# Per-batch channel mix, dense layer with routed low-rank update, residual

A Trainium2 kernel in raw Bass, and a series of changes to it. Each change is traced through the code, then its result is given.

Sixteen groups of four batches pass through the kernel, each as 128 rows. Per group the tensor engine mixes `x_sb` with a block-diagonal `w_bd` into `h_ps`, then multiplies the result by `wag` (dense, low-rank and gate columns together), with both operands split into high and low f32r parts, into a head bank and a tail bank of `acc`. The scalar engine makes the high parts, fills `w_bd` and runs the exponentials; the vector engine makes the low parts, picks the rank, weighs it and adds `x`; gpsimd gathers weights and sync moves the loads and stores. Many of the per-group buffers alternate over two or four copies by group number. Five programs, one per engine, are ordered by counting semaphores; all but gpsimd's run a prologue, a `Fori` loop of four slots and an epilogue.

## The reference

~~~python
import numpy as np
import jax
import jax.numpy as jnp
def _softmax(x, axis=-1):
    return jax.nn.softmax(x, axis=axis)
def _gelu(x):
    return jax.nn.gelu(x, approximate=True)
def _silu(x):
    return jax.nn.silu(x)
def _sigmoid(x):
    return jax.nn.sigmoid(x)
def _layernorm(x, axis=-1, eps=1e-05):
    m = jnp.mean(x, axis=axis, keepdims=True)
    v = jnp.var(x, axis=axis, keepdims=True)
    return (x - m) / jnp.sqrt(v + eps)
def _scatter_add(tgt, idx, src, axis=0):
    return tgt.at[idx].add(src)
def _segment_sum(src, seg, n):
    return jax.ops.segment_sum(src, seg, n)
kernel_name = 'mk_adaln_ffn_d1_seqx_r8_664633'
def setup_inputs(seed: int=0):
    np.random.seed(seed)
    _w = jnp.asarray
    def _rec_inputs():
        import jax
        import jax.numpy as jnp
        _rk = jax.random.key(seed)
        x = -7.109e-05 + 0.9999 * jax.random.normal(jax.random.fold_in(_rk, 1), (64, 32, 512), jnp.float32)
        _lenS = 32 - jax.random.randint(jax.random.fold_in(_rk, 7), (64,), 0, max(1, 32 // 4) + 1, jnp.int32)
        _lenS2 = 32 - jax.random.randint(jax.random.fold_in(_rk, 8), (64,), 0, max(1, 32 // 4) + 1, jnp.int32)
        itok_B_0_30 = jax.random.randint(jax.random.fold_in(_rk, 11), (64,), 0, 31, jnp.int32)
        return (x, itok_B_0_30)
    x, itok_B_0_30 = _rec_inputs()
    def _L0_cond_setup():
        import jax, jax.numpy as jnp
        import numpy as np
        B, C, D, T, S = (64, 32, 32, 512, 32)
        key = jax.random.key(seed)
        k1, k2, k3 = jax.random.split(key, 3)
        x = jax.random.normal(k1, (B, C, T), dtype=jnp.float32)
        subjects = jax.random.randint(k2, (B,), 0, S, dtype=jnp.int64)
        weights = jax.random.normal(k3, (S, C, D), dtype=jnp.float32) * (1.0 / np.sqrt(C))
        return {'x': x, 'subjects': subjects, 'weights': weights}
    _L0_cond_all = _L0_cond_setup()
    _L0_cond_in = {k: v for k, v in _L0_cond_all.items() if k in ('weights',)}
    del _L0_cond_all
    def _L0_ffn_setup():
        import jax, jax.numpy as jnp
        import numpy as np
        RANKS = (8, 16, 32, 64)
        TOPK = 1
        SCALING = 1.0 / 4
        key = jax.random.key(seed)
        ks = jax.random.split(key, 7)
        D_IN, D_OUT, MAX_R, N_RANKS = (512, 512, 64, len(RANKS))
        B_, S_ = (4, 256)
        return {'hidden_states': jax.random.normal(ks[0], (B_, S_, D_IN), jnp.float32), 'W': jax.random.normal(ks[1], (D_OUT, D_IN), jnp.float32) * 0.02, 'b': jax.random.normal(ks[2], (D_OUT,), jnp.float32) * 0.02, 'A': jax.random.normal(ks[3], (MAX_R, D_IN), jnp.float32) * 0.02, 'B': jnp.zeros((D_OUT, MAX_R), jnp.float32) + jax.random.normal(ks[4], (D_OUT, MAX_R), jnp.float32) * 0.02, 'gate_w': jax.random.normal(ks[5], (N_RANKS, D_IN), jnp.float32) * 0.02, 'gate_b': jax.random.normal(ks[6], (N_RANKS,), jnp.float32) * 0.02}
    _L0_ffn_all = _L0_ffn_setup()
    _L0_ffn_in = {k: v for k, v in _L0_ffn_all.items() if k in ('W', 'b', 'A', 'B', 'gate_w', 'gate_b')}
    del _L0_ffn_all
    return {'x': x, 'itok_B_0_30': itok_B_0_30, 'L0_cond_weights': _L0_cond_in['weights'], 'L0_ffn_W': _L0_ffn_in['W'], 'L0_ffn_b': _L0_ffn_in['b'], 'L0_ffn_A': _L0_ffn_in['A'], 'L0_ffn_B': _L0_ffn_in['B'], 'L0_ffn_gate_w': _L0_ffn_in['gate_w'], 'L0_ffn_gate_b': _L0_ffn_in['gate_b']}
def reference(x, itok_B_0_30, L0_cond_weights, L0_ffn_W, L0_ffn_b, L0_ffn_A, L0_ffn_B, L0_ffn_gate_w, L0_ffn_gate_b):
    import jax
    import jax.numpy as jnp
    def _L0_cond_ref(x, subjects, weights):
        import jax, jax.numpy as jnp
        import numpy as np
        B, C, D, T, S = (64, 32, 32, 512, 32)
        w = weights[subjects]
        return jnp.einsum('bct,bcd->bdt', x, w)
    def _L0_ffn_ref(hidden_states, W, b, A, B, gate_w, gate_b):
        import jax, jax.numpy as jnp
        import numpy as np
        RANKS = (8, 16, 32, 64)
        TOPK = 1
        SCALING = 1.0 / 4
        bsz, seq, d_in = hidden_states.shape
        out = jnp.einsum('bsd,od->bso', hidden_states, W) + b
        x = hidden_states.reshape(-1, d_in)
        scores = x @ gate_w.T + gate_b
        probs = jax.nn.softmax(scores, axis=-1)
        routing_weights, selected = jax.lax.top_k(probs, TOPK)
        routing_weights = routing_weights / jnp.sum(routing_weights, axis=-1, keepdims=True)
        lora_outputs = jnp.stack([x @ A[:r, :].T @ B[:, :r].T for r in RANKS], axis=1)
        sel = jnp.take_along_axis(lora_outputs, selected[:, :, None], axis=1)
        final = jnp.sum(sel * routing_weights[:, :, None], axis=1)
        return out + final.reshape(bsz, seq, -1)
    x = x + _L0_ffn_ref(_L0_cond_ref(x, itok_B_0_30, L0_cond_weights), L0_ffn_W, L0_ffn_b, L0_ffn_A, L0_ffn_B, L0_ffn_gate_w, L0_ffn_gate_b)
    return x
_drawn_inputs = setup_inputs
def setup_inputs(seed=0):
    import zlib
    import numpy as np
    out = dict(_drawn_inputs(seed))
    spreads = {}
    factors = {'L0_ffn_b': 3.188, 'L0_ffn_gate_b': 27.801}
    for name, (base, spread) in spreads.items():
        noise = np.random.default_rng([zlib.crc32(name.encode()), seed]).standard_normal(out[name].shape)
        drawn = base * np.exp(spread * noise) if base else spread * noise
        out[name] = jnp.asarray(drawn.astype(out[name].dtype))
    for name, factor in factors.items():
        out[name] = (out[name] * factor).astype(out[name].dtype)
    return out
~~~

## The kernel

This version passes the check below.

~~~python
import concourse.bass as bass
from concourse import mybir
from contextlib import ExitStack
def kernel_body(
    nc: bass.Bass,
    x: bass.AP,
    subject: bass.AP,
    cond_w: bass.AP,
    wag: bass.AP,
    lora_b: bass.AP,
    gate_b: bass.AP,
    out: bass.AP,
):
    f32 = mybir.dt.float32
    f32r = mybir.dt.float32r
    i32 = mybir.dt.int32
    ALU = mybir.AluOpType
    ACT = mybir.ActivationFunctionType
    AX = mybir.AxisListType
    P = 128
    NB, C, T = x.shape
    QB = P // C
    NG = NB // QB
    KT = T // P
    R = wag.shape[1] - T - gate_b.shape[1]
    NR = gate_b.shape[1]
    RANKS = (8, 16, 32, 64)
    COLS = T + R + NR
    HALF = T // 2
    BANK = 512
    TAIL = COLS - HALF
    UN = 4
    LAST = NG // UN - 1
    WARM = 14
    x_rows = x.rearrange("b c t -> (b c) t")
    out_rows = out.rearrange("b c t -> (b c) t")
    w_rows = cond_w.rearrange("s c d -> (s c) d")
    ctx = ExitStack()
    with ctx:
        def sb(name, shape, dt=f32):
            return ctx.enter_context(nc.sbuf_tensor(name, shape, dt))
        def pb(name, shape):
            return ctx.enter_context(nc.psum_tensor(name, shape, f32))
        def sem(name):
            return ctx.enter_context(nc.semaphore(name))
        x_sb = [sb(f"x_sb{i}", [P, T]) for i in range(UN)]
        out_sb = [sb(f"out_sb{i}", [P, T]) for i in range(2)]
        ids = sb("ids", [P, NG], i32)
        chan = sb("chan", [P, 1], i32)
        chan_f = sb("chan_f", [P, 1])
        rows = sb("rows", [P, NG], i32)
        w_gat = [sb(f"w_gat{i}", [P, C]) for i in range(UN)]
        w_bd = [sb(f"w_bd{i}", [P, P]) for i in range(UN)]
        wag_raw = sb("wag_raw", [P, KT, COLS])
        wag_hi = sb("wag_hi", [P, KT, COLS], f32r)
        wag_lo = sb("wag_lo", [P, KT, COLS], f32r)
        lb_raw = sb("lb_raw", [P, T])
        lb_sub = sb("lb_sub", [P, T])
        bt_hi = sb("bt_hi", [P, T], f32r)
        bt_lo = sb("bt_lo", [P, T], f32r)
        gate_bias = sb("gate_bias", [P, NR])
        ident = sb("ident", [P, P])
        set_limit = sb("set_limit", [P, R])
        set_bit = sb("set_bit", [P, NR])
        h_hi = [sb(f"h_hi{i}", [P, T], f32r) for i in range(2)]
        h_lo = [sb(f"h_lo{i}", [P, T], f32r) for i in range(2)]
        neg_score = sb("neg_score", [P, NR])
        neg_top = sb("neg_top", [P, 1])
        picked = sb("picked", [P, NR])
        chosen = sb("chosen", [P, 1])
        expd = sb("expd", [P, NR])
        expsum = sb("expsum", [P, 1])
        inv_sum = sb("inv_sum", [P, 1])
        exp_top = sb("exp_top", [P, 1])
        prob_top = sb("prob_top", [P, 1])
        inv_top = sb("inv_top", [P, 1])
        u_kept = sb("u_kept", [P, R])
        u_prob = sb("u_prob", [P, R])
        u_sel = [sb(f"u_sel{i}", [P, 2 * R]) for i in range(2)]
        u_hilo = sb("u_hilo", [P, P], f32r)
        u_one = sb("u_one", [P, P], f32r)
        h_ps = [pb(f"h_ps{i}", [P, T]) for i in range(2)]
        acc = [pb(f"acc{i}", [P, 2 * BANK]) for i in range(2)]
        u_ps = pb("u_ps", [P, BANK])
        Y0 = BANK - HALF
        U0 = Y0 + T
        S0 = U0 + R
        wag_in = [sem(f"wag_in{k}") for k in range(KT)]
        lb_in = sem("lb_in")
        gate_in = sem("gate_in")
        x_in = [sem(f"x_in{i}") for i in range(UN)]
        stored = [sem(f"stored{i}") for i in range(2)]
        last_stored = sem("last_stored")
        ids_in = sem("ids_in")
        chan_made = sem("chan_made")
        rows_made = sem("rows_made")
        gathered = [sem(f"gathered{i}") for i in range(UN)]
        w_ready = sem("w_ready")
        zeroed = sem("zeroed")
        ident_made = sem("ident_made")
        warmed = sem("warmed")
        sets_made = sem("sets_made")
        u_one_zeroed = sem("u_one_zeroed")
        u_one_set = sem("u_one_set")
        wag_hi_made = sem("wag_hi_made")
        wag_lo_made = sem("wag_lo_made")
        bt_hi_made = sem("bt_hi_made")
        bt_lo_made = sem("bt_lo_made")
        mixed = sem("mixed")
        h_hi_made = sem("h_hi_made")
        h_lo_made = sem("h_lo_made")
        tail_done = sem("tail_done")
        main_done = sem("main_done")
        top_made = sem("top_made")
        exp_done = sem("exp_done")
        rank_step = sem("rank_step")
        weigh_step = sem("weigh_step")
        u_sel_made = sem("u_sel_made")
        u_turned = sem("u_turned")
        u_copied = sem("u_copied")
        y_ready = sem("y_ready")
        added = sem("added")
        def at(n, r):
            return n + r // UN, r % UN
        def count(n, r):
            return n * UN + r
        block = ctx.enter_context(nc.Block())
        @block.sync
        def _(sp):
            def load_x(n, r):
                sp.dma_start(x_sb[r][:, :], x_rows[bass.ds(count(n, r) * P, P), :]).then_inc(x_in[r], 16)
            def store(n, r):
                sp.wait_ge(added, 2 * count(n, r) + 2)
                sp.dma_start(out_rows[bass.ds(count(n, r) * P, P), :], out_sb[r % 2][:, :]).then_inc(stored[r % 2], 16)
            def load_wag(k):
                sp.dma_start(wag_raw[:, k, :], wag[k * P:(k + 1) * P, :]).then_inc(wag_in[k], 16)
            sp.dma_start(ids[:, :], subject.unsqueeze(1).broadcast_to([QB, C, NG])).then_inc(ids_in, 16)
            load_wag(0)
            load_x(0, 0)
            for k in range(1, KT):
                load_wag(k)
            load_x(0, 1)
            sp.dma_start(lb_raw[:, :], lora_b[:, :]).then_inc(lb_in, 16)
            sp.dma_start(gate_bias[:, :], gate_b.to_broadcast([P, NR])).then_inc(gate_in, 16)
            load_x(0, 2)
            load_x(0, 3)
            with sp.Fori(0, LAST) as n:
                for r in range(UN):
                    store(n, r)
                    load_x(n + 1, r)
            for r in range(UN - 1):
                store(LAST, r)
            for half, cols in ((1, slice(HALF, T)), (2, slice(0, HALF))):
                sp.wait_ge(added, 2 * (NG - 1) + half)
                sp.dma_start(out_rows[(NG - 1) * P:NG * P, cols], out_sb[(NG - 1) % 2][:, cols]).then_inc(last_stored, 16)
            for i in range(2):
                sp.wait_ge(stored[i], 16 * (NG // 2 - (i == (NG - 1) % 2)))
            sp.wait_ge(last_stored, 32)
        @block.gpsimd
        def _(pool):
            for q in range(QB):
                pool.iota(chan[q * C:(q + 1) * C, :], pattern=[[0, 1]], base=0, channel_multiplier=1).then_inc(chan_made, 1)
            pool.wait_ge(chan_made, QB)
            pool.memset(ident[:, :], 0.0).then_inc(ident_made, 1)
            pool.wait_ge(ident_made, 1)
            pool.affine_select(out=ident[:, :], in_=ident[:, :], compare_op=ALU.not_equal, fill=1.0,
                               base=0, pattern=[[-1, P]], channel_multiplier=1).then_inc(ident_made, 1)
            pool.wait_ge(ident_made, 2)
            pool.wait_ge(rows_made, 1)
            for g in range(NG):
                if g >= UN:
                    pool.wait_ge(w_ready, QB * (g - UN + 1))
                pool.indirect_dma_start(w_gat[g % UN][:, :], None, w_rows,
                                        bass.IndirectOffsetOnAxis(ap=rows[:, g:g + 1], axis=0)).then_inc(gathered[g % UN], 16)
        @block.scalar
        def _(act):
            def spread(n, r, reused):
                act.wait_ge(gathered[r], 16 * (n + 1))
                if reused:
                    act.wait_ge(mixed, count(n, r) - UN + 1)
                for q in range(QB):
                    s = slice(q * C, (q + 1) * C)
                    act.activation(w_bd[r][s, s], w_gat[r][s, :], ACT.Copy).then_inc(w_ready, 1)
            def weights_high(k):
                act.wait_ge(wag_in[k], 16)
                act.activation(wag_hi[:, k, :], wag_raw[:, k, :], ACT.Copy).then_inc(wag_hi_made, 1)
            def h_high(n, r, reused):
                act.wait_ge(mixed, count(n, r) + 1)
                if reused:
                    act.wait_ge(main_done, count(n, r) - 1)
                act.activation(h_hi[r % 2][:, :], h_ps[r % 2][:, :], ACT.Copy).then_inc(h_hi_made, 1)
            def exps(n, r):
                act.wait_ge(top_made, count(n, r) + 1)
                act.activation(expd[:, :], neg_score[:, :], ACT.Exp, bias=neg_top[:, 0:1], scale=-1.0,
                               accum_out=expsum[:, :]).then_inc(exp_done, 1)
            def u_out(n, r, reused):
                act.wait_ge(u_turned, count(n, r) + 1)
                if reused:
                    act.wait_ge(y_ready, 2 * count(n, r))
                act.activation(u_hilo[:, :], u_ps[:, 0:P], ACT.Copy).then_inc(u_copied, 1)
                act.activation(u_one[0:R, :], u_ps[0:R, 0:P], ACT.Copy).then_inc(u_copied, 1)
            act.wait_ge(zeroed, UN)
            act.activation(u_one[R:P, :], w_bd[UN - 1][R:P, :], ACT.Copy).then_inc(u_one_zeroed, 1)
            weights_high(0)
            weights_high(1)
            spread(0, 0, False)
            weights_high(2)
            spread(0, 1, False)
            h_high(0, 0, False)
            weights_high(3)
            h_high(0, 1, False)
            spread(0, 2, False)
            act.wait_ge(lb_in, 16)
            act.activation(bt_hi[0:R, :], lb_raw[0:R, :], ACT.Copy).then_inc(bt_hi_made, 1)
            act.activation(bt_hi[R:P, :], lb_raw[0:R, :], ACT.Copy).then_inc(bt_hi_made, 1)
            act.activation(lb_sub[0:R, :].bitcast(f32r), lb_raw[0:R, :], ACT.Copy).then_inc(bt_hi_made, 1)
            act.activation(lb_sub[96:P, :].bitcast(f32r), lb_raw[96:P, :], ACT.Copy).then_inc(bt_hi_made, 1)
            exps(0, 0)
            def slot(n, r, spread_reused, u_reused):
                h_high(*at(n, r + 1), True)
                spread(*at(n, r + 2), spread_reused)
                u_out(*at(n, r - 1), u_reused)
                exps(*at(n, r))
            slot(0, 1, False, False)
            with act.Fori(0, LAST) as n:
                for r in range(2, 2 + UN):
                    slot(n, r, True, True)
            h_high(LAST, UN - 1, True)
            u_out(LAST, UN - 3, True)
            exps(LAST, UN - 2)
            u_out(LAST, UN - 2, True)
            exps(LAST, UN - 1)
            u_out(LAST, UN - 1, True)
        @block.tensor
        def _(pe):
            def mix(n, r, reused):
                pe.wait_ge(x_in[r], 16 * (n + 1))
                pe.wait_ge(w_ready, QB * (count(n, r) + 1))
                if reused:
                    pe.wait_ge(h_lo_made, count(n, r) - 1)
                for k in range(KT):
                    mm = pe.matmul(h_ps[r % 2][:, k * P:(k + 1) * P], x_sb[r][:, k * P:(k + 1) * P], w_bd[r][:, :],
                                   start=True, stop=True)
                mm.then_inc(mixed, 1)
            BANKS = {"tail": (slice(BANK, BANK + TAIL), slice(HALF, COLS)),
                     "head": (slice(Y0, BANK), slice(0, HALF))}
            def product(r, bank, h, w, first, last, made=None):
                to, cols = BANKS[bank]
                for k in range(KT):
                    if made is not None:
                        pe.wait_ge(made, k + 1)
                    mm = pe.matmul(acc[r % 2][:, to], h[r % 2][:, k * P:(k + 1) * P], w[:, k, cols],
                                   start=first and k == 0, stop=last and k == KT - 1)
                return mm
            def main_tail(n, r, reused):
                pe.wait_ge(h_hi_made, count(n, r) + 1)
                if reused:
                    pe.wait_ge(added, 2 * count(n, r) - 3)
                product(r, "tail", h_hi, wag_hi, True, False)
                product(r, "tail", h_hi, wag_lo, False, False)
                pe.wait_ge(h_lo_made, count(n, r) + 1)
                product(r, "tail", h_lo, wag_hi, False, True).then_inc(tail_done, 1)
            def main_head_high(n, r, reused):
                if reused:
                    pe.wait_ge(added, 2 * count(n, r) - 2)
                product(r, "head", h_hi, wag_hi, True, False)
            def main_head_rest(n, r):
                product(r, "head", h_hi, wag_lo, False, False)
                product(r, "head", h_lo, wag_hi, False, True).then_inc(main_done, 1)
            def turn(n, r, reused):
                pe.wait_ge(u_sel_made, count(n, r) + 1)
                if reused:
                    pe.wait_ge(u_copied, 2 * count(n, r))
                pe.transpose(u_ps[:, 0:P], u_sel[r % 2][:, :], ident[:, :]).then_inc(u_turned, 1)
            def lora(n, r):
                for to, cols in ((slice(BANK, BANK + HALF), slice(HALF, T)), (slice(Y0, BANK), slice(0, HALF))):
                    for copies, (u, b) in enumerate(((u_hilo, bt_hi), (u_one, bt_lo))):
                        if cols.start == HALF:
                            pe.wait_ge(u_copied, 2 * count(n, r) + 1 + copies)
                        mm = pe.matmul(acc[r % 2][:, to], u[:, :], b[:, cols], start=False, stop=False,
                                       skip_group_check=True)
                    mm.then_inc(y_ready, 1)
            pe.wait_ge(ident_made, 2)
            for _ in range(WARM):
                mm = pe.matmul(acc[1][:, 0:P], ident[:, :], ident[:, :], start=True, stop=True)
            mm.then_inc(warmed, 1)
            mix(0, 0, False)
            mix(0, 1, False)
            pe.wait_ge(h_hi_made, 1)
            product(0, "tail", h_hi, wag_hi, True, False, wag_hi_made)
            main_head_high(0, 0, False)
            product(0, "tail", h_hi, wag_lo, False, False, wag_lo_made)
            pe.wait_ge(h_lo_made, 1)
            product(0, "tail", h_lo, wag_hi, False, True).then_inc(tail_done, 1)
            main_head_rest(0, 0)
            pe.wait_ge(bt_hi_made, 4)
            pe.wait_ge(bt_lo_made, 1)
            pe.wait_ge(u_one_set, 2)
            def slot(n, r, acc_reused, u_reused):
                mix(*at(n, r + 1), True)
                main_tail(*at(n, r), acc_reused)
                main_head_high(*at(n, r), acc_reused)
                turn(*at(n, r - 1), u_reused)
                main_head_rest(*at(n, r))
                lora(*at(n, r - 1))
            slot(0, 1, False, False)
            slot(0, 2, True, True)
            with pe.Fori(0, LAST) as n:
                for r in range(3, 3 + UN):
                    slot(n, r, True, True)
            main_tail(LAST, UN - 1, True)
            main_head_high(LAST, UN - 1, True)
            turn(LAST, UN - 2, True)
            main_head_rest(LAST, UN - 1)
            lora(LAST, UN - 2)
            turn(LAST, UN - 1, True)
            lora(LAST, UN - 1)
        @block.vector
        def _(dve):
            for i in range(UN):
                dve.memset(w_bd[i][:, :], 0.0).then_inc(zeroed, 1)
            dve.wait_ge(chan_made, QB)
            dve.tensor_copy(chan_f[:, :], chan[:, :]).then_inc(chan_made, 1)
            start = 0
            for j, end in enumerate(RANKS):
                dve.memset(set_limit[:, start:end], float(2 ** (NR - j))).then_inc(sets_made, 1)
                dve.memset(set_bit[:, j:j + 1], float(2 ** (NR - 1 - j))).then_inc(sets_made, 1)
                start = end
            dve.memset(lb_sub[64:96, :], 0.0).then_inc(sets_made, 1)
            dve.wait_ge(u_one_zeroed, 1)
            dve.memset(u_one[64:65, :].bitcast(f32), 1.0).then_inc(u_one_set, 1)
            dve.memset(u_one[96:97, :].bitcast(f32), 1.0).then_inc(u_one_set, 1)
            dve.wait_ge(chan_made, QB + 1)
            dve.wait_ge(ids_in, 16)
            dve.tensor_scalar(rows[:, :], ids[:, :], float(C), chan_f[:, 0:1], ALU.mult, ALU.add).then_inc(rows_made, 1)
            for k in range(KT):
                dve.wait_ge(wag_hi_made, k + 1)
                dve.tensor_tensor(wag_lo[:, k, :], wag_raw[:, k, :], wag_hi[:, k, :].bitcast(f32),
                                  ALU.subtract).then_inc(wag_lo_made, 1)
            def h_low(n, r, reused):
                dve.wait_ge(h_hi_made, count(n, r) + 1)
                if reused:
                    dve.wait_ge(main_done, count(n, r) - 1)
                dve.tensor_tensor(h_lo[r % 2][:, :], h_ps[r % 2][:, :], h_hi[r % 2][:, :].bitcast(f32),
                                  ALU.subtract).then_inc(h_lo_made, 1)
            RANK_STEPS = 3
            def rank(n, r):
                done = count(n, r) * RANK_STEPS
                dve.wait_ge(tail_done, count(n, r) + 1)
                dve.scalar_tensor_tensor(out=neg_score[:, :], in0=acc[r % 2][:, S0:S0 + NR], scalar=-1.0,
                                         in1=gate_bias[:, :], op0=ALU.mult, op1=ALU.subtract).then_inc(rank_step, 1)
                dve.wait_ge(rank_step, done + 1)
                dve.tensor_reduce(neg_top[:, :], neg_score[:, :], AX.X, ALU.min).then_inc(top_made, 1)
                dve.wait_ge(top_made, count(n, r) + 1)
                dve.scalar_tensor_tensor(out=picked[:, :], in0=neg_score[:, :], scalar=neg_top[:, 0:1],
                                         in1=set_bit[:, :], op0=ALU.is_le, op1=ALU.mult,
                                         accum_out=chosen[:, :]).then_inc(rank_step, 1)
                dve.wait_ge(rank_step, done + 2)
                dve.scalar_tensor_tensor(out=u_kept[:, :], in0=set_limit[:, :], scalar=chosen[:, 0:1],
                                         in1=acc[r % 2][:, U0:U0 + R], op0=ALU.is_gt, op1=ALU.mult).then_inc(rank_step, 1)
            WEIGH_STEPS = 6
            def weigh(n, r):
                done = count(n, r) * WEIGH_STEPS
                u = u_sel[r % 2]
                dve.wait_ge(exp_done, count(n, r) + 1)
                dve.reciprocal(inv_sum[:, :], expsum[:, :]).then_inc(weigh_step, 1)
                dve.tensor_reduce(exp_top[:, :], expd[:, :], AX.X, ALU.max).then_inc(weigh_step, 1)
                dve.wait_ge(weigh_step, done + 2)
                dve.tensor_scalar(prob_top[:, :], exp_top[:, :], inv_sum[:, 0:1], None, ALU.mult).then_inc(weigh_step, 1)
                dve.wait_ge(weigh_step, done + 3)
                dve.reciprocal(inv_top[:, :], prob_top[:, :]).then_inc(weigh_step, 1)
                dve.wait_ge(rank_step, (count(n, r) + 1) * RANK_STEPS)
                dve.tensor_scalar(u_prob[:, :], u_kept[:, :], prob_top[:, 0:1], None, ALU.mult).then_inc(weigh_step, 1)
                dve.wait_ge(weigh_step, done + 5)
                dve.tensor_scalar(u[:, 0:R].bitcast(f32r), u_prob[:, :], inv_top[:, 0:1], None,
                                  ALU.mult).then_inc(weigh_step, 1)
                dve.wait_ge(weigh_step, done + 6)
                dve.scalar_tensor_tensor(out=u[:, R:2 * R], in0=u_prob[:, :], scalar=inv_top[:, 0:1], in1=u[:, 0:R],
                                         op0=ALU.mult, op1=ALU.subtract).then_inc(u_sel_made, 1)
            def add(n, r, reused):
                if reused:
                    dve.wait_ge(stored[r % 2], (n * (UN // 2) + r // 2) * 16)
                for half, cols in ((1, slice(HALF, T)), (2, slice(0, HALF))):
                    dve.wait_ge(y_ready, 2 * count(n, r) + half)
                    dve.tensor_tensor(out_sb[r % 2][:, cols], acc[r % 2][:, Y0 + cols.start:Y0 + cols.stop],
                                      x_sb[r][:, cols], ALU.add).then_inc(added, 1)
            h_low(0, 0, False)
            h_low(0, 1, False)
            dve.wait_ge(bt_hi_made, 4)
            dve.wait_ge(sets_made, 2 * NR + 1)
            dve.tensor_tensor(bt_lo[:, :], lb_raw[:, :], lb_sub[:, :], ALU.subtract).then_inc(bt_lo_made, 1)
            dve.wait_ge(gate_in, 16)
            rank(0, 0)
            def slot(n, r, out_reused):
                weigh(*at(n, r - 1))
                h_low(*at(n, r + 1), True)
                rank(*at(n, r))
                add(*at(n, r - 1), out_reused)
            slot(0, 1, False)
            slot(0, 2, False)
            with dve.Fori(0, LAST) as n:
                for r in range(3, 3 + UN):
                    slot(n, r, True)
            weigh(LAST, UN - 2)
            rank(LAST, UN - 1)
            weigh(LAST, UN - 1)
            add(LAST, UN - 2, True)
            add(LAST, UN - 1, True)
def kernel(x, itok_B_0_30, L0_cond_weights, L0_ffn_W, L0_ffn_b, L0_ffn_A, L0_ffn_B, L0_ffn_gate_w, L0_ffn_gate_b):
    import numpy as _np
    import concourse.bacc as _bacc
    from concourse import mybir as _mybir
    from concourse.bass_utils import run_bass_kernel_spmd as _run
    w, a, g = (_np.asarray(t) for t in (L0_ffn_W, L0_ffn_A, L0_ffn_gate_w))
    bt, b = _np.asarray(L0_ffn_B).T, _np.asarray(L0_ffn_b).reshape(1, -1)
    quadrant = 32
    gap = _np.zeros((quadrant - 1, b.shape[1]), b.dtype)
    lora_b = _np.concatenate([bt, b, gap, b, gap], axis=0)
    batches = 128 // x.shape[1]
    subject = _np.asarray(itok_B_0_30).reshape(-1, batches).T
    laid = {
        "x": _np.asarray(x),
        "subject": subject,
        "cond_w": _np.asarray(L0_cond_weights),
        "wag": _np.concatenate([w.T, a.T, g.T], axis=1),
        "lora_b": lora_b,
        "gate_b": _np.asarray(L0_ffn_gate_b).reshape(1, -1),
    }
    nc = _bacc.Bacc("TRN2", target_bir_lowering=False, num_devices=1)
    arrays, args = {}, []
    for name, t in laid.items():
        t = _np.ascontiguousarray(t)
        arrays[f"in_{name}_dram"] = t
        args.append(nc.dram_tensor(f"in_{name}_dram", t.shape, _mybir.dt.from_np(t.dtype), kind="ExternalInput").ap())
    args.append(nc.dram_tensor("out_0_dram", laid["x"].shape, _mybir.dt.from_np(laid["x"].dtype), kind="ExternalOutput").ap())
    kernel_body(nc, *args)
    r = _run(nc, [arrays], core_ids=[0])
    return r.results[0]["out_0_dram"]
~~~

## The check

Each version is built for the chip and then run in the instruction-level simulator with its race detector on. The run must end, and the outputs must be finite and agree with the reference within bounds. A version can fail by a data race (a PSUM bank conflict among them), a semaphore race, a deadlock, NaN or inf, wrong values, a read of memory that it has not written, or a refusal by the build. The simulator fills memory that was never written with NaN and refuses most reads of bytes that still belong to an earlier tile.

## Change 1, to the kernel above

~~~diff
--- before.py
+++ after.py
@@ -31,7 +31,7 @@
     TAIL = COLS - HALF
     UN = 4
     LAST = NG // UN - 1
-    WARM = 14
+    WARM = 12
     x_rows = x.rearrange("b c t -> (b c) t")
     out_rows = out.rearrange("b c t -> (b c) t")
     w_rows = cond_w.rearrange("s c d -> (s c) d")
@@ -137,8 +137,10 @@
             sp.dma_start(ids[:, :], subject.unsqueeze(1).broadcast_to([QB, C, NG])).then_inc(ids_in, 16)
             load_wag(0)
             load_x(0, 0)
-            for k in range(1, KT):
+            for k in range(1, KT - 1):
                 load_wag(k)
+            sp.wait_ge(x_in[0], 16)
+            load_wag(KT - 1)
             load_x(0, 1)
             sp.dma_start(lb_raw[:, :], lora_b[:, :]).then_inc(lb_in, 16)
             sp.dma_start(gate_bias[:, :], gate_b.to_broadcast([P, NR])).then_inc(gate_in, 16)
@@ -205,9 +207,8 @@
             weights_high(1)
             spread(0, 0, False)
             weights_high(2)
-            spread(0, 1, False)
+            weights_high(3)
             h_high(0, 0, False)
-            weights_high(3)
             h_high(0, 1, False)
             spread(0, 2, False)
             act.wait_ge(lb_in, 16)
@@ -228,8 +229,8 @@
             h_high(LAST, UN - 1, True)
             u_out(LAST, UN - 3, True)
             exps(LAST, UN - 2)
+            exps(LAST, UN - 1)
             u_out(LAST, UN - 2, True)
-            exps(LAST, UN - 1)
             u_out(LAST, UN - 1, True)
         @block.tensor
         def _(pe):
@@ -264,8 +265,8 @@
                 if reused:
                     pe.wait_ge(added, 2 * count(n, r) - 2)
                 product(r, "head", h_hi, wag_hi, True, False)
-            def main_head_rest(n, r):
                 product(r, "head", h_hi, wag_lo, False, False)
+            def main_head_low(n, r):
                 product(r, "head", h_lo, wag_hi, False, True).then_inc(main_done, 1)
             def turn(n, r, reused):
                 pe.wait_ge(u_sel_made, count(n, r) + 1)
@@ -292,27 +293,27 @@
             product(0, "tail", h_hi, wag_lo, False, False, wag_lo_made)
             pe.wait_ge(h_lo_made, 1)
             product(0, "tail", h_lo, wag_hi, False, True).then_inc(tail_done, 1)
-            main_head_rest(0, 0)
+            main_head_low(0, 0)
             pe.wait_ge(bt_hi_made, 4)
             pe.wait_ge(bt_lo_made, 1)
             pe.wait_ge(u_one_set, 2)
             def slot(n, r, acc_reused, u_reused):
                 mix(*at(n, r + 1), True)
                 main_tail(*at(n, r), acc_reused)
+                turn(*at(n, r - 1), u_reused)
                 main_head_high(*at(n, r), acc_reused)
-                turn(*at(n, r - 1), u_reused)
-                main_head_rest(*at(n, r))
                 lora(*at(n, r - 1))
+                main_head_low(*at(n, r))
             slot(0, 1, False, False)
             slot(0, 2, True, True)
             with pe.Fori(0, LAST) as n:
                 for r in range(3, 3 + UN):
                     slot(n, r, True, True)
             main_tail(LAST, UN - 1, True)
+            turn(LAST, UN - 2, True)
             main_head_high(LAST, UN - 1, True)
-            turn(LAST, UN - 2, True)
-            main_head_rest(LAST, UN - 1)
             lora(LAST, UN - 2)
+            main_head_low(LAST, UN - 1)
             turn(LAST, UN - 1, True)
             lora(LAST, UN - 1)
         @block.vector
@@ -334,6 +335,12 @@
             dve.wait_ge(ids_in, 16)
             dve.tensor_scalar(rows[:, :], ids[:, :], float(C), chan_f[:, 0:1], ALU.mult, ALU.add).then_inc(rows_made, 1)
             for k in range(KT):
+                if k == 2:
+                    dve.wait_ge(gathered[1], 16)
+                    dve.wait_ge(w_ready, QB)
+                    for q in range(QB):
+                        s = slice(q * C, (q + 1) * C)
+                        dve.tensor_copy(w_bd[1][s, s], w_gat[1][s, :]).then_inc(w_ready, 1)
                 dve.wait_ge(wag_hi_made, k + 1)
                 dve.tensor_tensor(wag_lo[:, k, :], wag_raw[:, k, :], wag_hi[:, k, :].bitcast(f32),
                                   ALU.subtract).then_inc(wag_lo_made, 1)
~~~

The change moves the `wag_lo` head product into `main_head_high`, reorders `turn` and `lora`, gives `w_bd[1]`'s first fill to the vector engine, and shifts start-up loads and final `exps`. Two things are to be checked: whether `w_ready` counts fills in group order with two engines incrementing it, and whether every head product reads `wag_lo` only after `wag_lo_made` covers the slice.

`spread(0, 0, False)` on the scalar engine takes `w_ready` to 4. The vector copies into `w_bd[1]` stand behind `dve.wait_ge(w_ready, QB)` and take it to 8. `spread(0, 2, False)` follows `h_high(0, 1, False)`, which waits for `mixed` at 2, and `mix(0, 1, False)` gives that only after `w_ready` is at 8. Counts 4, 8 and 12 stand for groups 0, 1 and 2.

`main_head_high(0, 0, False)` now also runs `product(r, "head", h_hi, wag_lo, False, False)`, with `made` at None. By then the tensor queue has waited for `h_hi_made` at 1 and `wag_hi_made` up to 4, both scalar counts, and for `w_ready` at 8. The last four of that 8 are vector copies under `if k == 2`: behind the subtracts for slices 0 and 1, in front of the one for slice 2.

So slices 0 and 1 are covered. The head matmul for k = 2 reads the head columns of `wag_lo[:, 2, :]` while its subtract may still be pending; the `wag_lo_made` waits sit in the tail product on the next line. Read and write race.

Verdict: it fails with a data race.

Result: the version failed with a data race.

~~~text
RaceCondition: Single-core race (core 0)
READ(wag_lo) without proper synchronization with prior op WRITE(wag_lo) which is DVE instruction #24, but this READ is only synchronized with DVE instructions through #23.
Prior Instruction I-910 : DVE TensorTensor wait:S[wag_hi_made]>=3 out=[dt.float32r@wag_lo_set+1160:[[2320, 128], [1, 580]]] in=[dt.float32@wag_raw_set+1160:[[2320, 128], [1, 580]], dt.float32@wag_hi_set+1160:[[2320, 128], [1, 580]]] op=AluOpType.subtract  update:S[wag_lo_made]++1
Current Instruction I-464 :  PE Matmult out=[dt.float32@acc0_set+256:[[1024, 128], [1, 256]]] in=[dt.float32r@wag_lo_set+1160:[[2320, 128], [1, 256]], dt.float32r@h_hi0_set+256:[[512, 128], [1, 128]]] start_tensor_calc=False stop_tensor_calc=False tile_size=(128, 128) tile_position=(0, 0) 
  F
~~~

## Change 2, to the kernel above

~~~diff
--- before.py
+++ after.py
@@ -31,7 +31,7 @@
     TAIL = COLS - HALF
     UN = 4
     LAST = NG // UN - 1
-    WARM = 14
+    WARM = 12
     x_rows = x.rearrange("b c t -> (b c) t")
     out_rows = out.rearrange("b c t -> (b c) t")
     w_rows = cond_w.rearrange("s c d -> (s c) d")
@@ -137,8 +137,10 @@
             sp.dma_start(ids[:, :], subject.unsqueeze(1).broadcast_to([QB, C, NG])).then_inc(ids_in, 16)
             load_wag(0)
             load_x(0, 0)
-            for k in range(1, KT):
+            for k in range(1, KT - 1):
                 load_wag(k)
+            sp.wait_ge(x_in[0], 16)
+            load_wag(KT - 1)
             load_x(0, 1)
             sp.dma_start(lb_raw[:, :], lora_b[:, :]).then_inc(lb_in, 16)
             sp.dma_start(gate_bias[:, :], gate_b.to_broadcast([P, NR])).then_inc(gate_in, 16)
@@ -205,9 +207,8 @@
             weights_high(1)
             spread(0, 0, False)
             weights_high(2)
-            spread(0, 1, False)
+            weights_high(3)
             h_high(0, 0, False)
-            weights_high(3)
             h_high(0, 1, False)
             spread(0, 2, False)
             act.wait_ge(lb_in, 16)
@@ -228,8 +229,8 @@
             h_high(LAST, UN - 1, True)
             u_out(LAST, UN - 3, True)
             exps(LAST, UN - 2)
+            exps(LAST, UN - 1)
             u_out(LAST, UN - 2, True)
-            exps(LAST, UN - 1)
             u_out(LAST, UN - 1, True)
         @block.tensor
         def _(pe):
@@ -264,8 +265,8 @@
                 if reused:
                     pe.wait_ge(added, 2 * count(n, r) - 2)
                 product(r, "head", h_hi, wag_hi, True, False)
-            def main_head_rest(n, r):
                 product(r, "head", h_hi, wag_lo, False, False)
+            def main_head_low(n, r):
                 product(r, "head", h_lo, wag_hi, False, True).then_inc(main_done, 1)
             def turn(n, r, reused):
                 pe.wait_ge(u_sel_made, count(n, r) + 1)
@@ -292,27 +293,28 @@
             product(0, "tail", h_hi, wag_lo, False, False, wag_lo_made)
             pe.wait_ge(h_lo_made, 1)
             product(0, "tail", h_lo, wag_hi, False, True).then_inc(tail_done, 1)
-            main_head_rest(0, 0)
+            product(0, "head", h_hi, wag_lo, False, False)
+            main_head_low(0, 0)
             pe.wait_ge(bt_hi_made, 4)
             pe.wait_ge(bt_lo_made, 1)
             pe.wait_ge(u_one_set, 2)
             def slot(n, r, acc_reused, u_reused):
                 mix(*at(n, r + 1), True)
                 main_tail(*at(n, r), acc_reused)
+                turn(*at(n, r - 1), u_reused)
                 main_head_high(*at(n, r), acc_reused)
-                turn(*at(n, r - 1), u_reused)
-                main_head_rest(*at(n, r))
                 lora(*at(n, r - 1))
+                main_head_low(*at(n, r))
             slot(0, 1, False, False)
             slot(0, 2, True, True)
             with pe.Fori(0, LAST) as n:
                 for r in range(3, 3 + UN):
                     slot(n, r, True, True)
             main_tail(LAST, UN - 1, True)
+            turn(LAST, UN - 2, True)
             main_head_high(LAST, UN - 1, True)
-            turn(LAST, UN - 2, True)
-            main_head_rest(LAST, UN - 1)
             lora(LAST, UN - 2)
+            main_head_low(LAST, UN - 1)
             turn(LAST, UN - 1, True)
             lora(LAST, UN - 1)
         @block.vector
@@ -334,6 +336,12 @@
             dve.wait_ge(ids_in, 16)
             dve.tensor_scalar(rows[:, :], ids[:, :], float(C), chan_f[:, 0:1], ALU.mult, ALU.add).then_inc(rows_made, 1)
             for k in range(KT):
+                if k == 2:
+                    dve.wait_ge(gathered[1], 16)
+                    dve.wait_ge(w_ready, QB)
+                    for q in range(QB):
+                        s = slice(q * C, (q + 1) * C)
+                        dve.tensor_copy(w_bd[1][s, s], w_gat[1][s, :]).then_inc(w_ready, 1)
                 dve.wait_ge(wag_hi_made, k + 1)
                 dve.tensor_tensor(wag_lo[:, k, :], wag_raw[:, k, :], wag_hi[:, k, :].bitcast(f32),
                                   ALU.subtract).then_inc(wag_lo_made, 1)
~~~

The change regroups the head products, with an explicit `wag_lo` product in the prologue, reorders `turn` and `lora`, and moves `w_bd[1]`'s first fill to the vector engine. Two things are to be checked: whether group 0's head sum takes each product exactly once, with `wag_lo` already written, and whether `w_ready` reaches each threshold only after the fills it stands for.

`main_head_high(0, 0, False)` stays in the prologue, and its body now holds two products: `h_hi` with `wag_hi`, then `h_hi` with `wag_lo`. Further down, `product(0, "head", h_hi, wag_lo, False, False)` adds the second again, so group 0's head columns take four products where three belong. The earlier call stands in front of the tail product that carries `wag_lo_made`. Up to there the tensor queue has waited on `wag_hi_made` up to 4 and `h_hi_made` at 1, both scalar counts, and on `w_ready` at 8.

For `w_ready`, `spread(0, 0, False)` gives 4, the vector copies behind `dve.wait_ge(w_ready, QB)` give 8, and `spread(0, 2, False)` is held through `mixed` at 2 until that 8. Each threshold is in group order.

Those copies stand between the subtracts for k = 1 and k = 2, so 8 covers `wag_lo` slices 0 and 1 only. The early head matmul on slice 2 reads bytes whose vector write is not ordered with it. The doubled product is issued later and touches only values, so this race is met first.

Verdict: it fails with a data race.

Result: the version failed with a data race.

~~~text
RaceCondition: Single-core race (core 0)
READ(wag_lo) without proper synchronization with prior op WRITE(wag_lo) which is DVE instruction #24, but this READ is only synchronized with DVE instructions through #23.
Prior Instruction I-914 : DVE TensorTensor wait:S[wag_hi_made]>=3 out=[dt.float32r@wag_lo_set+1160:[[2320, 128], [1, 580]]] in=[dt.float32@wag_raw_set+1160:[[2320, 128], [1, 580]], dt.float32@wag_hi_set+1160:[[2320, 128], [1, 580]]] op=AluOpType.subtract  update:S[wag_lo_made]++1
Current Instruction I-464 :  PE Matmult out=[dt.float32@acc0_set+256:[[1024, 128], [1, 256]]] in=[dt.float32r@wag_lo_set+1160:[[2320, 128], [1, 256]], dt.float32r@h_hi0_set+256:[[512, 128], [1, 128]]] start_tensor_calc=False stop_tensor_calc=False tile_size=(128, 128) tile_position=(0, 0) 
  F
~~~

## Change 3, to the kernel above

~~~diff
--- before.py
+++ after.py
@@ -62,8 +62,8 @@
         ident = sb("ident", [P, P])
         set_limit = sb("set_limit", [P, R])
         set_bit = sb("set_bit", [P, NR])
-        h_hi = [sb(f"h_hi{i}", [P, T], f32r) for i in range(2)]
-        h_lo = [sb(f"h_lo{i}", [P, T], f32r) for i in range(2)]
+        h_hi = [sb(f"h_hi{i}", [P, T], f32r) for i in range(UN)]
+        h_lo = [sb(f"h_lo{i}", [P, T], f32r) for i in range(UN)]
         neg_score = sb("neg_score", [P, NR])
         neg_top = sb("neg_top", [P, 1])
         picked = sb("picked", [P, NR])
@@ -135,11 +135,12 @@
             def load_wag(k):
                 sp.dma_start(wag_raw[:, k, :], wag[k * P:(k + 1) * P, :]).then_inc(wag_in[k], 16)
             sp.dma_start(ids[:, :], subject.unsqueeze(1).broadcast_to([QB, C, NG])).then_inc(ids_in, 16)
-            load_wag(0)
+            for k in range(KT - 1):
+                load_wag(k)
             load_x(0, 0)
-            for k in range(1, KT):
-                load_wag(k)
+            sp.wait_ge(wag_in[1], 16)
             load_x(0, 1)
+            load_wag(KT - 1)
             sp.dma_start(lb_raw[:, :], lora_b[:, :]).then_inc(lb_in, 16)
             sp.dma_start(gate_bias[:, :], gate_b.to_broadcast([P, NR])).then_inc(gate_in, 16)
             load_x(0, 2)
~~~

The change allocates `UN` buffers each for `h_hi` and `h_lo`, and reorders the initial `wag` and `x` loads with a sync-engine wait on `wag_in[1]`. Two things are to be checked: whether the writers and readers of `h_hi` and `h_lo` agree on index and reuse waits, and whether the new load order lets every start-up wait be met.

Writers and readers all index by `r % 2`: `h_high` writes `h_hi[r % 2]`, `h_low` writes `h_lo[r % 2]`, and `product` reads `h[r % 2]`. In lists of four, entries 0 and 1 carry the data and entries 2 and 3 stay idle. Group g shares a buffer with group g - 2. Its writers wait for `main_done` at `count(n, r) - 1`, that is g - 1, and the last matmul of group g - 2's final product raises `main_done` to g - 1. Reuse is ordered. The four extra tensors take 8 KiB per partition, and all SBUF tensors together about 70 KiB, against the 208 KiB that the Trainium skill's page "SBUF — State Buffer" gives as usable.

`load_wag(1)` is issued before `sp.wait_ge(wag_in[1], 16)`, and it copies a kernel input into a buffer not yet in use, so the wait ends. `load_x(0, 1)` and `load_wag(KT - 1)` follow. `weights_high(k)` waits on `wag_in[k]` and `mix` on `x_in[r]`, each raised by its own load. The sync queue first needs a compute result at `added` 2, in `store`, after all start-up loads.

Verdict: it passes the check.

Result: the version passed the check.

## Change 4, to the kernel above

This one passes the check and is taken as given; later changes start from it.

~~~diff
--- before.py
+++ after.py
@@ -137,8 +137,10 @@
             sp.dma_start(ids[:, :], subject.unsqueeze(1).broadcast_to([QB, C, NG])).then_inc(ids_in, 16)
             load_wag(0)
             load_x(0, 0)
-            for k in range(1, KT):
+            for k in range(1, KT - 1):
                 load_wag(k)
+            sp.wait_ge(x_in[0], 16)
+            load_wag(KT - 1)
             load_x(0, 1)
             sp.dma_start(lb_raw[:, :], lora_b[:, :]).then_inc(lb_in, 16)
             sp.dma_start(gate_bias[:, :], gate_b.to_broadcast([P, NR])).then_inc(gate_in, 16)
@@ -205,9 +207,8 @@
             weights_high(1)
             spread(0, 0, False)
             weights_high(2)
-            spread(0, 1, False)
+            weights_high(3)
             h_high(0, 0, False)
-            weights_high(3)
             h_high(0, 1, False)
             spread(0, 2, False)
             act.wait_ge(lb_in, 16)
@@ -228,8 +229,8 @@
             h_high(LAST, UN - 1, True)
             u_out(LAST, UN - 3, True)
             exps(LAST, UN - 2)
+            exps(LAST, UN - 1)
             u_out(LAST, UN - 2, True)
-            exps(LAST, UN - 1)
             u_out(LAST, UN - 1, True)
         @block.tensor
         def _(pe):
@@ -264,8 +265,8 @@
                 if reused:
                     pe.wait_ge(added, 2 * count(n, r) - 2)
                 product(r, "head", h_hi, wag_hi, True, False)
-            def main_head_rest(n, r):
                 product(r, "head", h_hi, wag_lo, False, False)
+            def main_head_low(n, r):
                 product(r, "head", h_lo, wag_hi, False, True).then_inc(main_done, 1)
             def turn(n, r, reused):
                 pe.wait_ge(u_sel_made, count(n, r) + 1)
@@ -288,31 +289,32 @@
             mix(0, 1, False)
             pe.wait_ge(h_hi_made, 1)
             product(0, "tail", h_hi, wag_hi, True, False, wag_hi_made)
-            main_head_high(0, 0, False)
+            product(0, "head", h_hi, wag_hi, True, False)
             product(0, "tail", h_hi, wag_lo, False, False, wag_lo_made)
             pe.wait_ge(h_lo_made, 1)
             product(0, "tail", h_lo, wag_hi, False, True).then_inc(tail_done, 1)
-            main_head_rest(0, 0)
+            product(0, "head", h_hi, wag_lo, False, False)
+            main_head_low(0, 0)
             pe.wait_ge(bt_hi_made, 4)
             pe.wait_ge(bt_lo_made, 1)
             pe.wait_ge(u_one_set, 2)
             def slot(n, r, acc_reused, u_reused):
                 mix(*at(n, r + 1), True)
                 main_tail(*at(n, r), acc_reused)
+                turn(*at(n, r - 1), u_reused)
                 main_head_high(*at(n, r), acc_reused)
-                turn(*at(n, r - 1), u_reused)
-                main_head_rest(*at(n, r))
                 lora(*at(n, r - 1))
+                main_head_low(*at(n, r))
             slot(0, 1, False, False)
             slot(0, 2, True, True)
             with pe.Fori(0, LAST) as n:
                 for r in range(3, 3 + UN):
                     slot(n, r, True, True)
             main_tail(LAST, UN - 1, True)
+            turn(LAST, UN - 2, True)
             main_head_high(LAST, UN - 1, True)
-            turn(LAST, UN - 2, True)
-            main_head_rest(LAST, UN - 1)
             lora(LAST, UN - 2)
+            main_head_low(LAST, UN - 1)
             turn(LAST, UN - 1, True)
             lora(LAST, UN - 1)
         @block.vector
@@ -334,6 +336,12 @@
             dve.wait_ge(ids_in, 16)
             dve.tensor_scalar(rows[:, :], ids[:, :], float(C), chan_f[:, 0:1], ALU.mult, ALU.add).then_inc(rows_made, 1)
             for k in range(KT):
+                if k == 2:
+                    dve.wait_ge(gathered[1], 16)
+                    dve.wait_ge(w_ready, QB)
+                    for q in range(QB):
+                        s = slice(q * C, (q + 1) * C)
+                        dve.tensor_copy(w_bd[1][s, s], w_gat[1][s, :]).then_inc(w_ready, 1)
                 dve.wait_ge(wag_hi_made, k + 1)
                 dve.tensor_tensor(wag_lo[:, k, :], wag_raw[:, k, :], wag_hi[:, k, :].bitcast(f32),
                                   ALU.subtract).then_inc(wag_lo_made, 1)
~~~

## Change 5, on top of change 4

~~~diff
--- before.py
+++ after.py
@@ -31,7 +31,7 @@
     TAIL = COLS - HALF
     UN = 4
     LAST = NG // UN - 1
-    WARM = 14
+    WARM = 12
     x_rows = x.rearrange("b c t -> (b c) t")
     out_rows = out.rearrange("b c t -> (b c) t")
     w_rows = cond_w.rearrange("s c d -> (s c) d")
@@ -207,8 +207,9 @@
             weights_high(1)
             spread(0, 0, False)
             weights_high(2)
+            spread(0, 1, False)
+            h_high(0, 0, False)
             weights_high(3)
-            h_high(0, 0, False)
             h_high(0, 1, False)
             spread(0, 2, False)
             act.wait_ge(lb_in, 16)
~~~

The change shortens the warm-up to 12 matmuls, adds `spread(0, 1, False)` to the scalar engine's prologue, and places `weights_high(3)` between the two `h_high` calls. Two things are to be checked: whether the scalar prologue's waits can all be met in the new order, and whether `w_bd[1]` has one ordered writer per fill, with `w_ready` rising by `QB` per group.

The scalar prologue now runs `weights_high(2)`, `spread(0, 1, False)`, `h_high(0, 0, False)`, `weights_high(3)`, `h_high(0, 1, False)`. `spread` needs `gathered[1]` at 16, from a gather issued after `rows_made`. `h_high(0, 0, False)` needs `mixed` at 1, for which `mix(0, 0, False)` needs `x_in[0]` and `w_ready` at 4. `wag_in[3]` comes from a load issued once `x_in[0]` is at 16. These waits can all be met.

`spread(0, 1, False)` writes the four diagonal blocks of `w_bd[1]`. The vector engine still copies the same four blocks under `if k == 2`, behind `gathered[1]` at 16 and `w_ready` at 4. `spread(0, 0, False)` alone fills that 4, before the scalar engine touches `w_bd[1]`, so the first vector copy is unordered against the first scalar block.

Both copy the same fp32 values; a chip is harmed through the count. Group 1 now adds eight, so 8 can mean two blocks from each engine, and 12 can precede `spread(0, 2, False)`. That fault needs a vector copy to have run, so the double write is met first.

Verdict: it fails with a data race.

Result: the version failed with a data race.

~~~text
RaceCondition: Single-core race (core 0)
WRITE(w_bd1) without proper synchronization with prior op WRITE(w_bd1) which is Activation instruction #9, but this WRITE is only synchronized with Activation instructions through #7.
Prior Instruction I-268 : ACT Activation wait:S[gathered1]>=16 out=[dt.float32@w_bd1_set:[[128, 32], [1, 32]]] in=[dt.float32@w_gat1_set:[[32, 32], [1, 32]], 0, 1, 0] func=ActivationFunctionType.Copy  update:S[w_ready]++1
Current Instruction I-910 : DVE TensorCopy wait:S[w_ready]>=4 out=[dt.float32@w_bd1_set:[[128, 32], [1, 32]]] in=[dt.float32@w_gat1_set:[[32, 32], [1, 32]]]  update:S[w_ready]++1
~~~

## Change 6, on top of change 4

~~~diff
--- before.py
+++ after.py
@@ -31,7 +31,7 @@
     TAIL = COLS - HALF
     UN = 4
     LAST = NG // UN - 1
-    WARM = 14
+    WARM = 12
     x_rows = x.rearrange("b c t -> (b c) t")
     out_rows = out.rearrange("b c t -> (b c) t")
     w_rows = cond_w.rearrange("s c d -> (s c) d")
@@ -137,10 +137,8 @@
             sp.dma_start(ids[:, :], subject.unsqueeze(1).broadcast_to([QB, C, NG])).then_inc(ids_in, 16)
             load_wag(0)
             load_x(0, 0)
-            for k in range(1, KT - 1):
+            for k in range(1, KT):
                 load_wag(k)
-            sp.wait_ge(x_in[0], 16)
-            load_wag(KT - 1)
             load_x(0, 1)
             sp.dma_start(lb_raw[:, :], lora_b[:, :]).then_inc(lb_in, 16)
             sp.dma_start(gate_bias[:, :], gate_b.to_broadcast([P, NR])).then_inc(gate_in, 16)
~~~

The change shortens the warm-up to 12 matmuls and issues all `wag` loads after the first in one loop, without the sync-engine wait on `x_in[0]` before the last. Two things are to be checked: whether each reader of `wag_raw` and `x_sb` waits on its own load's semaphore, and whether nothing relies on the warm-up's length to order accesses to `acc[1]`.

`weights_high(k)` waits for `wag_in[k]` at 16, and only `load_wag(k)` raises that semaphore. The scalar queue takes k = 0, 1, 2, 3 in order, so `wag_hi_made` at k + 1 also tells the vector subtract that `wag_raw[:, k, :]` has landed. `mix` waits for `x_in[r]` at `16 * (n + 1)`, and `add` reads `x_sb[r]` behind `y_ready`, raised by matmuls after that `mix`. The Trainium skill's page "DMA: Bandwidth & Descriptors" says completion is not FIFO per issuing engine; here one semaphore per start-up load leaves nothing resting on issue order. The removed `sp.wait_ge(x_in[0], 16)` paced the last `wag` load and those behind it, and guarded no buffer, since `wag_raw` slice 3 is written once.

The warm-up's twelve matmuls write `acc[1][:, 0:P]`. Group 1's tail and head products write columns 256 to 835 of `acc[1]` later in the same tensor queue, with `start` set on the first matmul of each bank. Vector reads of `acc[1]` wait for `tail_done` at 2 or for `y_ready`, both raised by matmuls behind the warm-up. The order comes from the queue and these counts, whatever `WARM` is.

Verdict: it passes the check.

Result: the version passed the check.
